# A change to a kernel

A Trainium2 kernel in Tile for eight cores. Each change is traced through the code before it is run; then its result is given, and at the end why.

## The inputs

From the reference program:

~~~python
kernel_name = 'mk_flamingo_gated_d1_seqx_r4_c88f54'
~~~

The reference program's inputs, by name, type and shape, before any split over the cores:

~~~text
x: bfloat16 [32, 112, 256]
ctx_1024: bfloat16 [32, 375, 256]
g_xattn: bfloat16 [1]
g_ffn: bfloat16 [1]
L0_xattn_Wq: bfloat16 [256, 256]
L0_xattn_bq: bfloat16 [256]
L0_xattn_Wk: bfloat16 [256, 256]
L0_xattn_bk: bfloat16 [256]
L0_xattn_Wv: bfloat16 [256, 256]
L0_xattn_bv: bfloat16 [256]
L0_xattn_Wo: bfloat16 [256, 256]
L0_xattn_bo: bfloat16 [256]
L0_xattn_w1: bfloat16 [64, 3]
L0_xattn_b1: bfloat16 [64]
L0_xattn_w2: bfloat16 [64, 64]
L0_xattn_b2: bfloat16 [64]
L0_xattn_w3: bfloat16 [1, 64]
L0_xattn_b3: bfloat16 [1]
L0_ffn_w_gate: bfloat16 [1024, 256]
L0_ffn_w_up: bfloat16 [1024, 256]
L0_ffn_w_down: bfloat16 [256, 1024]
~~~

## The kernel

This version passes the check below.

~~~python
import math
from contextlib import ExitStack
from concourse import mybir
from concourse.kernels.custom_comms.mesh import tile_mesh_allgather_device
AF = mybir.ActivationFunctionType
OP = mybir.AluOpType
AX = mybir.AxisListType
ET = mybir.EngineType
F32 = mybir.dt.float32
F16 = mybir.dt.float16
BF = mybir.dt.bfloat16
CORES = ("core_a", "core_b", "hbm")
GROUPS = [list(range(8))]
B, S, K, D, H, DK, G = 4, 112, 375, 256, 16, 16, 4
KP = 125
MAGIC = 1536.0
LOG_T_MIN, LOG_T_MAX = math.log(0.1), math.log(10.0)
LAG = 8
def input_shard_spec():
    return {
        "x": (CORES, None, None),
        "ctx_1024": (CORES, None, None),
        "L0_ffn_w_gate": (CORES, None),
        "L0_ffn_w_up": (CORES, None),
        "L0_ffn_w_down": (None, CORES),
    }
def kernel(tc, ins, outs):
    nc = tc.nc
    act = nc.scalar.activation
    ve, pe, gp = nc.vector, nc.tensor, nc.gpsimd
    out = outs[0]
    x_d, ctx_d = ins["x"], ins["ctx_1024"]
    with ExitStack() as es:
        cst = es.enter_context(tc.sbuf_pool(name="cst", bufs=1))
        rot = es.enter_context(tc.sbuf_pool(name="rot", bufs=2))
        sml = es.enter_context(tc.sbuf_pool(name="sml", bufs=4))
        psS = es.enter_context(tc.psum_pool(name="psS", bufs=1))
        psT = es.enter_context(tc.psum_pool(name="psT", bufs=3))
        psM = es.enter_context(tc.psum_pool(name="psM", bufs=3))
        es.enter_context(tc.manual_schedule(engines={ET.PE, ET.DVE, ET.Activation, ET.Pool}))
        def pm(shape=(128, 512), dt=F32):
            return psM.tile(list(shape), dt, name="pm", tag="pm")
        xs = cst.tile([S, B, D], BF, name="xs")
        cx = cst.tile([128, B, 3, D], BF, name="cx")
        w_sb = {n: cst.tile([128, 2, D], BF, name="w" + n) for n in ("Wq", "Wk", "Wv", "Wo")}
        def ldw(eng, n):
            eng.dma_start(out=w_sb[n][:], in_=ins["L0_xattn_" + n][:, :].rearrange("(a p) d -> p a d", p=128))
        def ldc(b):
            nc.sync.dma_start(out=cx[0:KP, b], in_=ctx_d[b, :, :].rearrange("(p t) d -> p t d", t=3))
        R_OFF = {}
        off = 0
        for n, sz in (("bq", 256), ("bk", 256), ("bv", 256), ("bo", 256), ("w1", 192), ("w3", 64),
                      ("b1", 64), ("b2", 64), ("b3", 1), ("gx", 1), ("gf", 1)):
            R_OFF[n] = (off, sz)
            off += sz
        rows = cst.tile([1, off + 1], BF, name="rows")
        def rw(n, a=0, e=None):
            o, sz = R_OFF[n]
            return rows[0:1, o + a:o + (sz if e is None else e)]
        warm = cst.tile([1, 2], F32, name="warm")
        ldc(0)
        ldw(nc.scalar, "Wk")
        for n in ("bk", "bq"):
            nc.scalar.dma_start(out=rw(n), in_=ins["L0_xattn_" + n][:].rearrange("(o f) -> o f", o=1))
        nc.sync.dma_start(out=xs[:, 0], in_=x_d[0, :, :])
        ldw(nc.sync, "Wq")
        ve.memset(warm[:], 0.0)
        act(warm[:, 0:1], warm[:, 1:2], AF.Exp)
        nc.sync.dma_start(out=xs[:, 1:B], in_=x_d[1:B, :, :].rearrange("b t d -> t b d"))
        ldc(1)
        ldw(nc.sync, "Wv")
        for n in ("bv", "bo", "b1", "b2", "b3"):
            nc.sync.dma_start(out=rw(n), in_=ins["L0_xattn_" + n][:].rearrange("(o f) -> o f", o=1))
        nc.sync.dma_start(out=rw("w1"), in_=ins["L0_xattn_w1"][:, :].flatten().rearrange("(o f) -> o f", o=1))
        nc.sync.dma_start(out=rw("w3"), in_=ins["L0_xattn_w3"][:, :])
        nc.sync.dma_start(out=rw("gx"), in_=ins["g_xattn"][:].rearrange("(o f) -> o f", o=1))
        nc.sync.dma_start(out=rw("gf"), in_=ins["g_ffn"][:].rearrange("(o f) -> o f", o=1))
        w2s = cst.tile([64, 64], BF, name="w2s")
        nc.sync.dma_start(out=w2s[:], in_=ins["L0_xattn_w2"][:, :])
        ldw(nc.sync, "Wo")
        fw = cst.tile([128, 3, D], BF, name="fw")
        nc.sync.dma_start(out=fw[:, 0, :], in_=ins["L0_ffn_w_gate"][:, :])
        nc.sync.dma_start(out=fw[:, 1, :], in_=ins["L0_ffn_w_up"][:, :])
        nc.sync.dma_start(out=fw[:, 2, :].rearrange("p (a f) -> p a f", a=2),
                          in_=ins["L0_ffn_w_down"][:, :].rearrange("(a p) f -> p a f", p=128))
        ldc(2)
        ldc(3)
        idn = cst.tile([128, 128], BF, name="idn")
        gp.memset(idn[:], 0.0)
        gp.affine_select(out=idn[:], in_=idn[:], compare_op=OP.not_equal, fill=1.0, base=0,
                         pattern=[[-1, 128]], channel_multiplier=1)
        wqT = cst.tile([128, 2, G, 4, 32], BF, name="wqT")
        wkT = cst.tile([128, 2, G, 4, 32], BF, name="wkT")
        ve.memset(wkT[:].rearrange("p a g j r -> p (a g j r)").bitcast(F32), 0.0)
        ve.memset(wqT[:].rearrange("p a g j r -> p (a g j r)").bitcast(F32), 0.0)
        mhalf = cst.tile([128, 4], F32, name="mhalf")
        gp.memset(mhalf[:], -0.5)
        pbq = cst.tile([1, 2, G, 4, 32], BF, name="pbq")
        ve.memset(pbq[:], 0.0)
        ve.memset(pbq[:, 1, :, :, 0:1], 1.0)
        ones_r = cst.tile([1, 128], BF, name="ones_r")
        ve.memset(ones_r[:], 1.0)
        ones_k = cst.tile([128, 1], BF, name="ones_k")
        ve.memset(ones_k[:], 1.0)
        idx = cst.tile([128, 113], BF, name="idx")
        gp.tensor_copy(idx[0:S, 0:S], idn[0:S, 0:S])
        gp.memset(idx[0:S, S:S + 1], 1.0)
        hm = cst.tile([128, 4], F32, name="hm")
        gp.memset(hm[:], 1.0 / K)
        gp.affine_select(out=hm[:], in_=hm[:], compare_op=OP.is_ge, fill=0.0, base=0,
                         pattern=[[-32, 4]], channel_multiplier=1)
        gp.affine_select(out=hm[:], in_=hm[:], compare_op=OP.is_ge, fill=0.0, base=31,
                         pattern=[[32, 4]], channel_multiplier=-1)
        QT = cst.tile([128, B, G, 128], BF, name="QT")
        KT_ = cst.tile([128, B, G, 384], BF, name="KT")
        Mx = cst.tile([S, B, G, 4, 32], BF, name="Mx")
        V = cst.tile([128, B, 3, H, 17], BF, name="V")
        gp.memset(QT[:, :, :, S + 1:128], 0.0)
        gp.memset(KT_[:, :, :, K:384], 0.0)
        xn = cst.tile([S, B, D], BF, name="xn")
        st = cst.tile([S, B, 6], F32, name="st")
        mv = cst.tile([S, B, 2], F32, name="mv")
        rs = cst.tile([S, B], F32, name="rs")
        def ln1(b):
            ve.bn_stats(st[:, b, :], xs[:, b, :])
            ve.bn_aggr(mv[:, b, :], st[:, b, :])
        def ln1r(b):
            gp.tensor_scalar(rs[:, b:b + 1], mv[:, b, 1:2], 1e-5, None, OP.add)
            gp.tensor_tensor(rs[:, b:b + 1], rs[:, b:b + 1], mhalf[0:S, 0:1], OP.pow)
        def ln1n(b):
            ve.tensor_scalar(xn[:, b, :], xs[:, b, :], mv[:, b, 0:1], rs[:, b:b + 1], OP.subtract, OP.mult)
        wvT = cst.tile([128, 2, D], BF, name="wvT")
        woT = cst.tile([128, 2, D], BF, name="woT")
        wT = {"Wq": wqT, "Wk": wkT, "Wv": wvT, "Wo": woT}
        def w_tr(n):
            p = pm((128, 2, 256), BF)
            for kt in range(2):
                for ob in range(2):
                    pe.transpose(p[:, kt, ob * 128:ob * 128 + 128], w_sb[n][:, ob, kt * 128:kt * 128 + 128], idn[:])
            return p
        def pad_view(w):
            return w[:].rearrange("p a g j r -> p a (g j) r")[:, :, :, 1:17]
        cTs = [cst.tile([128, 2, K], BF, name=f"cT{i}") for i in range(2)]
        def c_tr(b):
            p = pm((128, 2, 3, 126), BF)
            for a in range(2):
                for t in range(3):
                    pe.transpose(p[:, a, t, 0:KP], cx[0:KP, b, t, a * 128:a * 128 + 128], idn[0:KP, 0:KP])
            return p
        ksum = cst.tile([128, B, G], F32, name="ksum")
        qsum = cst.tile([128, B, G], F32, name="qsum")
        a0 = cst.tile([128, B, G, 4], BF, name="a0")
        cb = cst.tile([128, 24], F32, name="cb")
        xT_ = [cst.tile([128, 2, 113], BF, name=f"xT{i}") for i in range(2)]
        def x_tr(b):
            p = pm((128, 2, 113))
            for a in range(2):
                pe.matmul(p[:, a, :], lhsT=xn[:, b, a * 128:a * 128 + 128], rhs=idx[0:S, :], start=True, stop=True)
            return p
        def k_proj(b, g):
            pk = pm((128, K))
            cT = cTs[b % 2]
            for a in range(2):
                pe.matmul(pk[:], lhsT=wkT[:, a, g].rearrange("p j r -> p (j r)"), rhs=cT[:, a, :],
                          start=(a == 0), stop=(a == 1))
            act(KT_[:, b, g, 0:K], pk[:], AF.Identity, bias=cb[:, 4 + g:5 + g], accum_out=ksum[:, b, g:g + 1])
        def q_proj(b):
            pq = pm((128, G, 113))
            for g in range(G):
                for a in range(2):
                    pe.matmul(pq[:, g, :], lhsT=wqT[:, a, g].rearrange("p j r -> p (j r)"), rhs=xT_[b % 2][:, a, :],
                              start=(a == 0), stop=(a == 1))
            ve.tensor_tensor(QT[:, b, :, 0:113], pq[:], cb[:, 0:4].unsqueeze(2).to_broadcast([128, G, 113]), OP.add)
        def v_proj(b, t):
            pv = pm((128, 256))
            for a in range(2):
                pe.matmul(pv[0:KP, :], lhsT=cTs[b % 2][:, a, t * KP:t * KP + KP], rhs=wvT[:, a, :], start=(a == 0), stop=(a == 1))
            act(V[0:KP, b, t, :, 1:17], pv[0:KP, :].rearrange("p (h d) -> p h d", d=16), AF.Copy)
        def means(b):
            gp.tensor_tensor(qsum[:, b, :], QT[:, b, :, S], cb[:, 16:20], OP.add)
            gp.tensor_tensor(qsum[:, b, :], qsum[:, b, :], ksum[:, b, :], OP.mult)
            gp.tensor_tensor(a0[:, b], qsum[:, b, :].unsqueeze(2).to_broadcast([128, G, 4]),
                             hm[:].unsqueeze(1).to_broadcast([128, G, 4]), OP.mult)
        def project(b):
            ln1(b)
            ln1r(b)
            yield
            p = c_tr(b)
            ve.tensor_copy(cTs[b % 2][:].rearrange("p a (t k) -> p a t k", t=3), p[:, :, :, 0:KP])
            yield
            ln1n(b)
            yield
            yield
            k_proj(b, 0)
            yield
            p = x_tr(b)
            act(xT_[b % 2][:], p[:], AF.Copy)
            yield
            k_proj(b, 1)
            yield
            q_proj(b)
            yield
            k_proj(b, 2)
            yield
            k_proj(b, 3)
            yield
            for t in range(3):
                v_proj(b, t)
                yield
            means(b)
            xcb(b)
        ln1(0)
        p = w_tr("Wk")
        act(pad_view(wkT), p[:].rearrange("p a (h d) -> p a h d", d=16), AF.Copy)
        ln1r(0)
        p = c_tr(0)
        ve.tensor_copy(cTs[0][:].rearrange("p a (t k) -> p a t k", t=3), p[:, :, :, 0:KP])
        for i, n in enumerate(("bq", "bk")):
            gp.tensor_copy(pbq[:, i].rearrange("o g j r -> o (g j) r")[:, :, 1:17],
                           rw(n).rearrange("o (h d) -> o h d", d=16))
        p = w_tr("Wq")
        ve.tensor_copy(pad_view(wqT), p[:].rearrange("p a (h d) -> p a h d", d=16))
        ln1n(0)
        pb = pm((128, 16))
        for i in range(2):
            for g in range(G):
                pe.matmul(pb[:, i * 4 + g:i * 4 + g + 1], lhsT=pbq[0:1, i, g].rearrange("o j r -> o (j r)"),
                          rhs=ones_r[0:1, 0:1], start=True, stop=True)
        ve.tensor_copy(cb[:, 0:8], pb[:, 0:8])
        ve.tensor_scalar(cb[:, 16:20], cb[:, 0:4], float(S - 1), None, OP.mult)
        k_proj(0, 0)
        p = x_tr(0)
        ve.tensor_copy(xT_[0][:], p[:])
        k_proj(0, 1)
        q_proj(0)
        gp.memset(Mx[:].rearrange("p b g j r -> p (b g j r)").bitcast(F32), 0.0)
        gp.memset(V[:, :, :, :, 0], 1.0)
        E1 = [cst.tile([128, 4, 3, 128], BF, name=f"e1_{i}") for i in range(3)]
        E2 = [cst.tile([128, 4, 3, 128], BF, name=f"e2_{i}") for i in range(2)]
        EA = [cst.tile([128, 4, 3, 128], BF, name=f"ea_{i}") for i in range(3)]
        for t in E1 + E2 + EA:
            gp.memset(t[:, :, :, S:128], 0.0)
        idh = cst.tile([128, 128], F16, name="idh")
        gp.tensor_copy(idh[:], idn[:])
        ones_f = cst.tile([128, 128], F32, name="ones_f")
        gp.memset(ones_f[:], 1.0)
        mag = cst.tile([128, 2], F32, name="mag")
        gp.memset(mag[:, 0:1], MAGIC)
        mone = cst.tile([64, 16], F32, name="mone")
        gp.memset(mone[:], -1.0)
        gp.memset(mag[:, 1:2], -MAGIC)
        xc = cst.tile([S, B, D], F32, name="xc")
        cv = cst.tile([S, 256], F32, name="cv")
        tg = cst.tile([128, 2], F32, name="tg")
        w1b = cst.tile([128, 3, 64], BF, name="w1b")
        w3b = cst.tile([64, 128], BF, name="w3b")
        w2T = cst.tile([64, 64], BF, name="w2T")
        bvb = cst.tile([128, 2, S], BF, name="bvb")
        def xcb(b):
            gp.tensor_tensor(xc[:, b, :], xs[:, b, :], cv[:], OP.add)
        def rest_of_setup():
            k_proj(0, 2)
            yield
            k_proj(0, 3)
            yield
            p = w_tr("Wv")
            act(wvT[:], p[:], AF.Copy)
            yield
            for t in range(3):
                v_proj(0, t)
                yield
            p = w_tr("Wo")
            act(woT[:], p[:], AF.Copy)
            yield
            pb = pm((128, 512))
            for a in range(2):
                pe.matmul(pb[:, a:1 + a], lhsT=rw("bv", a * 128, a * 128 + 128), rhs=ones_r[0:1, 0:1], start=True, stop=True)
            pe.matmul(pb[0:64, 2:3], lhsT=rw("b1"), rhs=ones_r[0:1, 0:1], start=True, stop=True)
            pe.matmul(pb[0:64, 3:4], lhsT=rw("b2"), rhs=ones_r[0:1, 0:1], start=True, stop=True)
            w1r = rw("w1").rearrange("o (d f) -> o f d", f=3)
            pe.matmul(pb[0:64, 4:5], lhsT=w1r[:, 2, :], rhs=ones_r[0:1, 0:1], start=True, stop=True)
            o0 = R_OFF["b3"][0]
            pe.matmul(pb[:, 5:8], lhsT=ones_r[0:1, :], rhs=rows[0:1, o0:o0 + 3], start=True, stop=True)
            pe.matmul(pb[:, 16:208], lhsT=ones_r[0:1, :], rhs=rw("w1"), start=True, stop=True)
            pe.matmul(pb[0:64, 208:336], lhsT=rw("w3"), rhs=ones_r[0:1, :], start=True, stop=True)
            ve.tensor_copy(cb[:, 8:10], pb[:, 0:2])
            ve.tensor_copy(cb[0:64, 10:13], pb[0:64, 2:5])
            ve.tensor_copy(cb[:, 13:16], pb[:, 5:8])
            pw1 = pb[:, 16:208].rearrange("p (d f) -> p f d", f=3)
            ve.tensor_copy(w1b[:, 0, :], pw1[:, 0, :])
            ve.tensor_scalar(w1b[:, 1, :], pw1[:, 1, :], -1.0, None, OP.mult)
            ve.tensor_scalar(w1b[:, 2, :], pw1[:, 2, :], 4.0 / (K - 1), None, OP.mult)
            ve.tensor_copy(w3b[:], pb[0:64, 208:336])
            yield
            p2 = pm((64, 64), BF)
            pe.transpose(p2[:], w2s[:], idn[0:64, 0:64])
            ve.tensor_copy(w2T[:], p2[:])
            gp.tensor_scalar(cb[0:64, 20:21], cb[0:64, 12:13], -1.0 / (K * (K - 1)), None, OP.mult)
            gp.tensor_tensor(cb[0:64, 20:21], cb[0:64, 20:21], cb[0:64, 10:11], OP.add)
            gp.tensor_scalar(cb[0:64, 20:21], cb[0:64, 20:21], 4.0 * S, None, OP.mult)
            act(tg[:], cb[:, 14:16], AF.Tanh)
            ve.tensor_copy(bvb[:], cb[:, 8:10].unsqueeze(2).to_broadcast([128, 2, S]))
            yield
            pc = pm((S, 256))
            for a in range(2):
                pe.matmul(pc[:], lhsT=bvb[:, a, :], rhs=woT[:, a, :], start=(a == 0), stop=False)
            pe.matmul(pc[:], lhsT=ones_r[0:1, 0:S], rhs=rw("bo"), start=False, stop=True)
            ve.tensor_scalar(cv[:], pc[:], tg[0:S, 0:1], None, OP.mult)
            yield
            means(0)
            xcb(0)
        asum = cst.tile([128, 4], F32, name="asum")
        allsum = cst.tile([128, 8, 4], F32, name="allsum")
        tsum = cst.tile([128, 4], F32, name="tsum")
        wa = cst.tile([128, 4], F32, name="wa")
        wth = cst.tile([128, 2, 4], F32, name="wth")
        wq3 = cst.tile([128, 768], BF, name="wq3")
        wn3 = cst.tile([128, 3, 256], BF, name="wn3")
        wt3 = cst.tile([128, 3, 256], BF, name="wt3")
        wall = cst.tile([128, 8, 768], BF, name="wall")
        def ffn_weights():
            ve.memset(asum[:, 3:4], 0.0)
            ve.tensor_reduce(asum[:, 0:3], fw[:], AX.X, OP.add, apply_absolute_value=True)
            yield
            tile_mesh_allgather_device(tc, allsum[:], asum[:], "R p f -> S p R f", replica_groups=GROUPS)
            for _ in range(12):
                yield
            ve.tensor_reduce(tsum[:], allsum[:].rearrange("p r f -> p f r"), AX.X, OP.add)
            pt = pm((128, 4))
            pe.matmul(pt[:], lhsT=ones_f[:], rhs=tsum[:], start=True, stop=True)
            yield
            ve.tensor_scalar(wa[:], pt[:], 1.0 / 262144.0, 1e-5, OP.mult, OP.max)
            ve.tensor_scalar(wth[:, 0, :], wa[:], 0.5, None, OP.mult)
            ve.tensor_scalar(wth[:, 1, :], wa[:], -0.5, None, OP.mult)
            yield
            for k in range(3):
                ve.tensor_scalar(wn3[:, k], fw[:, k], wth[:, 1, k:k + 1], None, OP.is_lt)
                ve.scalar_tensor_tensor(wt3[:, k], fw[:, k], wth[:, 0, k:k + 1], wn3[:, k], OP.is_gt, OP.subtract)
                yield
            pw = pm((128, 768), BF)
            for k in range(3):
                for a in range(2):
                    pe.transpose(pw[:, k * 256 + a * 128:k * 256 + a * 128 + 128], wt3[:, k, a * 128:a * 128 + 128], idn[:])
            act(wq3[:], pw[:], AF.Copy)
            yield
            tile_mesh_allgather_device(tc, wall[:], wq3[:], "R p f -> S p R f", replica_groups=GROUPS)
        QA = cst.tile([128, B, G, S], BF, name="QA")
        Q2 = cst.tile([128, B, G, S], BF, name="Q2")
        vstat = cst.tile([S, B, H], BF, name="vstat")
        def s_half(u, half):
            b, g = divmod(u, G)
            ps = psS.tile([128, 2, 512], F32, name="s", tag="s")
            for jj in range(2):
                j = 2 * half + jj
                pe.matmul(ps[:, jj, 0:K], lhsT=QT[32 * j:32 * j + 32, b, g, :], rhs=KT_[32 * j:32 * j + 32, b, g, 0:K],
                          start=True, stop=True)
            ve.tensor_reduce(Mx[:, b, g, 2 * half:2 * half + 2, 0], ps[0:S, :, 0:K], AX.X, OP.max, negate=True)
        def m_tr(u):
            b, g = divmod(u, G)
            p = pm((128, S))
            pe.matmul(p[:], lhsT=Mx[:, b, g].rearrange("p j r -> p (j r)"), rhs=idn[0:S, 0:S], start=True, stop=True)
            ve.tensor_tensor(QA[:, b, g, :], p[:], QT[:, b, g, 0:S], OP.add)
        def t_all(src, u, dst, scale):
            b, g = divmod(u, G)
            for j in range(4):
                p = psT.tile([128, 3, S], F32, name="t", tag="t")
                for t in range(3):
                    pe.matmul(p[:, t, :], lhsT=KT_[32 * j:32 * j + 32, b, g, t * KP:t * KP + 128],
                              rhs=src[32 * j:32 * j + 32, b, g, :], start=True, stop=True)
                act(dst[:, j, :, 0:S], p[:], AF.Exp, scale=scale)
        def square(u, half):
            e1, e2 = E1[u % 3], E2[u % 2]
            eng = gp if half == 0 else ve
            sl = slice(2 * half, 2 * half + 2)
            eng.tensor_tensor(e2[:, sl, :, 0:S], e1[:, sl, :, 0:S], e1[:, sl, :, 0:S], OP.mult)
        def sums_av(u, v):
            p = pm((128, 4, 20))
            if u is not None:
                bu, gu = divmod(u, G)
                for i, e in enumerate((E1[u % 3], E2[u % 2])):
                    for j in range(4):
                        for t in range(3):
                            c = 18 * i
                            pe.matmul(p[:, j, c:c + 1], lhsT=e[0:KP, j, t, :], rhs=ones_k[0:KP], start=(t == 0), stop=(t == 2))
            if v is not None:
                bv, gv = divmod(v, G)
                ea = EA[v % 3]
                for j in range(4):
                    for t in range(3):
                        pe.matmul(p[:, j, 1:18], lhsT=ea[0:KP, j, t, :], rhs=V[0:KP, bv, t, 4 * gv + j, :], start=(t == 0), stop=(t == 2))
            r = sml.tile([S, 4, 2], F32, name="sr")
            lo, hi = (0 if u is not None else 1), (2 if v is not None else 1)
            ve.reciprocal(r[:, :, lo:hi], p[0:S, :, lo:hi])
            return p, r
        def sums_av_post(u, v, p, r):
            if u is not None:
                bu, gu = divmod(u, G)
                r2 = sml.tile([S, 4], F32, name="sr2")
                ve.tensor_tensor(r2[:], p[0:S, :, 18], r[:, :, 0], OP.mult)
                gp.tensor_tensor(vstat[:, bu, 4 * gu:4 * gu + 4], r2[:], r[:, :, 0], OP.mult)
            if v is not None:
                bv, gv = divmod(v, G)
                ve.tensor_tensor(ob_[bv % 2][:, 64 * gv:64 * gv + 64].rearrange("p (j d) -> p j d", d=16), p[0:S, :, 2:18],
                                 r[:, :, 1].unsqueeze(2).to_broadcast([S, 4, 16]), OP.mult)
        AS = [0.254829592, -0.284496736, 1.421413741, -1.453152027, 1.061405429]
        def gelu(p, bias, sc, o):
            t_ = lambda n: sml.tile([64, 16], F32, name=n)
            z, ax, tt, e, sq, acc, m = (t_(n) for n in ("gz", "gax", "gtt", "ge", "gsq", "gacc", "gm"))
            if sc == 1.0:
                ve.tensor_scalar(z[:], p[:], 1.0 / (4.0 * S), bias, OP.mult, OP.add)
            else:
                ve.tensor_scalar(z[:], p[:], bias, None, OP.add)
            yield
            ve.scalar_tensor_tensor(ax[:], z[:], -1.0, z[:], OP.mult, OP.max)
            yield
            ve.tensor_scalar(tt[:], ax[:], 0.3275911 / math.sqrt(2.0) / sc, 1.0, OP.mult, OP.add)
            ve.tensor_tensor(sq[:], ax[:], ax[:], OP.mult)
            act(e[:], sq[:], AF.Exp, scale=-0.5 / (sc * sc))
            yield
            ve.reciprocal(tt[:], tt[:])
            ve.tensor_scalar(acc[:], tt[:], AS[4], None, OP.mult)
            yield
            ve.scalar_tensor_tensor(acc[:], acc[:], AS[3], tt[:], OP.add, OP.mult)
            ve.scalar_tensor_tensor(m[:], ax[:], -0.5, e[:], OP.mult, OP.mult)
            ve.scalar_tensor_tensor(acc[:], acc[:], AS[2], tt[:], OP.add, OP.mult)
            yield
            ve.scalar_tensor_tensor(acc[:], acc[:], AS[1], tt[:], OP.add, OP.mult)
            ve.scalar_tensor_tensor(acc[:], acc[:], AS[0], tt[:], OP.add, OP.mult)
            yield
            ve.tensor_tensor(acc[:], acc[:], m[:], OP.mult)
            ve.scalar_tensor_tensor(o[:], z[:], 0.0, acc[:], OP.max, OP.add)
            yield
        def gelu_p(p, bias, sc, o):
            t_ = lambda n: sml.tile([64, 16], F32, name=n)
            z, m0, ax, tt, e, sq, acc = (t_(n) for n in ("gz", "gm", "gax", "gtt", "ge", "gsq", "gacc"))
            if sc == 1.0:
                ve.tensor_scalar(z[:], p[:], 1.0 / (4.0 * S), bias, OP.mult, OP.add)
            else:
                ve.tensor_scalar(z[:], p[:], bias, None, OP.add)
            gp.tensor_tensor(sq[:], z[:], z[:], OP.mult)
            gp.tensor_scalar(m0[:], z[:], 0.0, None, OP.max)
            gp.tensor_scalar(ax[:], m0[:], 2.0, None, OP.mult)
            gp.tensor_tensor(ax[:], ax[:], z[:], OP.subtract)
            gp.tensor_scalar(tt[:], ax[:], 0.3275911 / math.sqrt(2.0) / sc, 1.0, OP.mult, OP.add)
            gp.tensor_tensor(tt[:], tt[:], mone[:], OP.pow)
            yield
            yield
            act(e[:], sq[:], AF.Exp, scale=-0.5 / (sc * sc))
            gp.tensor_scalar(acc[:], tt[:], -0.5 * AS[4], -0.5 * AS[3], OP.mult, OP.add)
            for c in (AS[2], AS[1], AS[0]):
                gp.tensor_tensor(acc[:], acc[:], tt[:], OP.mult)
                gp.tensor_scalar(acc[:], acc[:], -0.5 * c, None, OP.add)
            gp.tensor_tensor(tt[:], tt[:], ax[:], OP.mult)
            yield
            gp.tensor_tensor(acc[:], acc[:], tt[:], OP.mult)
            gp.tensor_tensor(acc[:], acc[:], e[:], OP.mult)
            gp.tensor_tensor(o[:], m0[:], acc[:], OP.add)
            yield
            yield
        def mlp(b):
            p = pm((64, 16))
            pe.matmul(p[:], lhsT=w1b[:, 0, :], rhs=a0[:, b].rearrange("p g j -> p (g j)"), start=True, stop=False)
            pe.matmul(p[:], lhsT=w1b[0:S, 1, :], rhs=Mx[:, b, :, :, 0].rearrange("p g j -> p (g j)"), start=False, stop=False)
            pe.matmul(p[:], lhsT=w1b[0:S, 2, :], rhs=vstat[:, b, :], start=False, stop=True)
            h1 = sml.tile([64, 16], BF, name="gh")
            gl = gelu if b == B - 1 else gelu_p
            yield from gl(p, cb[0:64, 20:21], 4.0 * S, h1)
            yield
            p = pm((64, 16))
            pe.matmul(p[:], lhsT=w2T[:], rhs=h1[:], start=True, stop=True)
            h2 = sml.tile([64, 16], BF, name="gh")
            yield from gl(p, cb[0:64, 11:12], 1.0, h2)
            yield
            p = pm((128, G))
            h2v = h2[:].rearrange("p (g j) -> p j g", j=4)
            for j in range(4):
                pe.matmul(p[32 * j:32 * j + 32, :], lhsT=w3b[:, 32 * j:32 * j + 32], rhs=h2v[:, j, :], start=True, stop=True,
                          tile_position=(0, 32 * j))
            lt = sml.tile([128, G], F32, name="lt")
            ve.tensor_scalar(lt[:], p[:], cb[:, 13:14], LOG_T_MIN, OP.add, OP.max)
            ve.tensor_scalar(lt[:], lt[:], LOG_T_MAX, None, OP.min)
            c = sml.tile([128, G], F32, name="c")
            act(c[:], lt[:], AF.Exp, scale=-1.0)
            yield
            ve.scalar_tensor_tensor(Q2[:, b], QA[:, b], 0.5, c[:].unsqueeze(2).to_broadcast([128, G, S]), OP.mult, OP.mult)
        ob_ = [cst.tile([S, D], BF, name=f"ob{i}") for i in range(2)]
        yall = cst.tile([S, B, 8, D], BF, name="yall")
        def ffn(b):
            o = ob_[b % 2]
            p = pm((128, 2, S), BF)
            for a in range(2):
                pe.transpose(p[:, a, :], o[:, a * 128:a * 128 + 128], idn[0:S, 0:S])
            oT = rot.tile([128, 2, S], BF, name="oT")
            act(oT[:], p[:], AF.Copy)
            yield
            p = pm((S, 256))
            for a in range(2):
                pe.matmul(p[:], lhsT=oT[:, a, :], rhs=woT[:, a, :], start=(a == 0), stop=(a == 1))
            x1 = rot.tile([S, D], F32, name="x1")
            ve.scalar_tensor_tensor(x1[:], p[:], tg[0:S, 0:1], xc[:, b, :], OP.mult, OP.add)
            yield
            s_ = sml.tile([S, 6], F32, name="fs")
            m_ = sml.tile([S, 2], F32, name="fm")
            ve.bn_stats(s_[:], x1[:])
            ve.bn_aggr(m_[:], s_[:])
            r_ = sml.tile([S, 1], F32, name="r_")
            gp.tensor_scalar(r_[:], m_[:, 1:2], 1e-5, None, OP.add)
            gp.tensor_tensor(r_[:], r_[:], mhalf[0:S, 0:1], OP.pow)
            xm = rot.tile([S, D], F32, name="xm")
            ve.tensor_scalar(xm[:], x1[:], m_[:, 0:1], None, OP.subtract)
            yield
            am = sml.tile([S, 1], F32, name="am")
            ve.tensor_reduce(am[:], xm[:], AX.X, OP.max, apply_absolute_value=True)
            yield
            a1 = sml.tile([S, 1], F32, name="a1")
            ve.tensor_scalar(a1[:], am[:], r_[:], 1e-5, OP.mult, OP.max)
            ia = sml.tile([S, 1], F32, name="ia")
            ve.reciprocal(ia[:], a1[:])
            f1 = sml.tile([S, 1], F32, name="f1")
            ve.tensor_scalar(f1[:], ia[:], r_[:], 127.0, OP.mult, OP.mult)
            ths = sml.tile([S, 1], F32, name="ths")
            kap = sml.tile([S, 1], F32, name="kap")
            gp.tensor_scalar(ths[:], a1[:], wa[0:S, 0:1], 0.5 / 127.0, OP.mult, OP.mult)
            gp.tensor_scalar(kap[:], a1[:], wa[0:S, 1:2], 1.0 / 127.0, OP.mult, OP.mult)
            gp.tensor_tensor(kap[:], kap[:], ths[:], OP.mult)
            yield
            xq = rot.tile([S, D], F16, name="xq")
            ve.tensor_scalar(xq[:], xm[:], f1[:], MAGIC, OP.mult, OP.add)
            yield
            p = pm((128, 2, S), F16)
            for a in range(2):
                pe.transpose(p[:, a, :], xq[:, a * 128:a * 128 + 128], idh[0:S, 0:S])
            xqT = rot.tile([128, 2, S], BF, name="xqT")
            act(xqT[:], p[:], AF.Identity, bias=mag[:, 1:2])
            yield
            h = rot.tile([S, 1024], F32, name="h")
            hx = sml.tile([S, 2], F32, name="hx")
            yield
            for c in range(4):
                cs = slice(256 * c, 256 * c + 256)
                p = pm((S, 2, 256))
                for k in range(2):
                    for a in range(2):
                        pe.matmul(p[:, k, :], lhsT=xqT[:, a, :],
                                  rhs=wall[:, 2 * c:2 * c + 2, 256 * k + 128 * a:256 * k + 128 * a + 128],
                                  start=(a == 0), stop=(a == 1))
                th = rot.tile([S, 256], F32, name="th")
                act(th[:], p[:, 0, :], AF.Tanh, scale=ths[:])
                yield
                hg = rot.tile([S, 256], F32, name="hg")
                ve.scalar_tensor_tensor(hg[:], th[:], 1.0, p[:, 0, :], OP.add, OP.mult)
                ve.tensor_tensor(h[:, cs], hg[:], p[:, 1, :], OP.mult)
                if c % 2:
                    ve.tensor_reduce(hx[:, c // 2:c // 2 + 1], h[:, 256 * c - 256:256 * c + 256], AX.X, OP.max, apply_absolute_value=True)
            yield
            a2 = sml.tile([S, 1], F32, name="a2")
            ve.tensor_scalar(a2[:], hx[:, 0:1], hx[:, 1:2], kap[:], OP.max, OP.mult)
            ve.tensor_scalar(a2[:], a2[:], 1e-5, None, OP.max)
            ia2 = sml.tile([S, 1], F32, name="ia2")
            ve.reciprocal(ia2[:], a2[:])
            f2 = sml.tile([S, 1], F32, name="f2")
            ve.tensor_scalar(f2[:], ia2[:], kap[:], 127.0, OP.mult, OP.mult)
            dd = sml.tile([S, 1], F32, name="dd")
            gp.tensor_scalar(dd[:], a2[:], wa[0:S, 2:3], 1.0 / 127.0, OP.mult, OP.mult)
            gp.tensor_tensor(dd[:], dd[:], tg[0:S, 1:2], OP.mult)
            yield
            hq = rot.tile([S, 1024], F16, name="hq")
            if b == B - 1:
                ve.tensor_scalar(hq[:, 0:512], h[:, 0:512], f2[:], MAGIC, OP.mult, OP.add)
            else:
                act(hq[:, 0:512], h[:, 0:512], AF.Identity, scale=f2[:], bias=mag[0:S, 0:1])
            yield
            act(hq[:, 512:1024], h[:, 512:1024], AF.Identity, scale=f2[:], bias=mag[0:S, 0:1])
            yield
            hT = rot.tile([128, 8, S], BF, name="hT")
            for c in range(2):
                p = pm((128, 4, S), F16)
                for k in range(4):
                    kk = 4 * c + k
                    pe.transpose(p[:, k, :], hq[:, 128 * kk:128 * kk + 128], idh[0:S, 0:S])
                if c == 0 and b == B - 1:
                    ve.tensor_scalar(hT[:, 0:4, :], p[:], MAGIC, None, OP.subtract)
                else:
                    act(hT[:, 4 * c:4 * c + 4, :], p[:], AF.Identity, bias=mag[:, 1:2])
                yield
            p = pm((S, 256))
            for k in range(8):
                pe.matmul(p[:], lhsT=hT[:, k, :], rhs=wall[:, k, 512:768], start=(k == 0), stop=(k == 7))
            y = rot.tile([S, D], BF, name="y")
            ve.scalar_tensor_tensor(y[:], p[:], dd[:], x1[:], OP.mult, OP.add)
            tile_mesh_allgather_device(tc, yall[:, b], y[:], "R p f -> S p R f", replica_groups=GROUPS)
            nc.sync.dma_start(out=out[:, :, :].rearrange("(r b) t d -> b t r d", b=B)[b], in_=yall[:, b])
        chains = []
        NU = B * G
        def tick():
            for c in list(chains):
                if next(c, 0) == 0:
                    chains.remove(c)
        for u in range(NU + LAG + 1):
            v = u - LAG
            if u == 0:
                chains.append(rest_of_setup())
            if u < NU and u % G == 1 and u // G + 1 < B:
                chains.append(project(u // G + 1))
            if u == 3:
                chains.append(ffn_weights())
            in_ = lambda i: 0 <= i < NU
            if in_(u):
                s_half(u, 0)
            if in_(u - 1):
                t_all(QA, u - 1, E1[(u - 1) % 3], 0.25)
                square(u - 1, 0)
            tick()
            pu, pv = (u - 2 if in_(u - 2) else None), (v - 1 if in_(v - 1) else None)
            if pu is not None or pv is not None:
                pp = sums_av(pu, pv)
            tick()
            if pu is not None or pv is not None:
                sums_av_post(pu, pv, *pp)
            if pu is not None and pu % G == G - 1:
                chains.append(mlp(pu // G))
            if pv is not None and pv % G == G - 1:
                chains.append(ffn(pv // G))
            tick()
            if in_(u):
                s_half(u, 1)
            if in_(v):
                t_all(Q2, v, EA[v % 3], 1.0)
            if in_(u - 1):
                square(u - 1, 1)
            tick()
            tick()
            if in_(u):
                m_tr(u)
            tick()
        while chains:
            tick()
~~~

## The check

Each version is built for the chip and then run in the instruction-level simulator with its race detector on. The run must end, and the outputs must be finite and agree with the reference within bounds. A version can fail by a data race, a semaphore race, a deadlock, NaN or inf, wrong values, a read of memory that it has not written, or a refusal by the build. The simulator fills memory that was never written with NaN and refuses most reads of bytes that still belong to an earlier tile. Tile gives a tile its slot at its first write; tiles of one tag take their slots in the order in which the code first writes them, while other ready work may be reordered; a deadlock over slots is found when the kernel is built.

## Change 1, to the kernel above

~~~diff
--- before.py
+++ after.py
@@ -35,8 +35,8 @@
         rot = es.enter_context(tc.sbuf_pool(name="rot", bufs=2))
         sml = es.enter_context(tc.sbuf_pool(name="sml", bufs=4))
         psS = es.enter_context(tc.psum_pool(name="psS", bufs=1))
-        psT = es.enter_context(tc.psum_pool(name="psT", bufs=3))
-        psM = es.enter_context(tc.psum_pool(name="psM", bufs=3))
+        psT = es.enter_context(tc.psum_pool(name="psT", bufs=2))
+        psM = es.enter_context(tc.psum_pool(name="psM", bufs=2))
         es.enter_context(tc.manual_schedule(engines={ET.PE, ET.DVE, ET.Activation, ET.Pool}))
         def pm(shape=(128, 512), dt=F32):
             return psM.tile(list(shape), dt, name="pm", tag="pm")
@@ -360,17 +360,19 @@
             p = pm((128, S))
             pe.matmul(p[:], lhsT=Mx[:, b, g].rearrange("p j r -> p (j r)"), rhs=idn[0:S, 0:S], start=True, stop=True)
             ve.tensor_tensor(QA[:, b, g, :], p[:], QT[:, b, g, 0:S], OP.add)
-        def t_all(src, u, dst, scale):
+        def t_all(src, u, dst, scale, halves):
             b, g = divmod(u, G)
-            for j in range(4):
-                p = psT.tile([128, 3, S], F32, name="t", tag="t")
+            for half in halves:
+                p = psT.tile([128, 2, 512], F32, name="t", tag="t")
                 for t in range(3):
-                    pe.matmul(p[:, t, :], lhsT=KT_[32 * j:32 * j + 32, b, g, t * KP:t * KP + 128],
-                              rhs=src[32 * j:32 * j + 32, b, g, :], start=True, stop=True)
-                act(dst[:, j, :, 0:S], p[:], AF.Exp, scale=scale)
+                    for jj in range(2):
+                        j = 2 * half + jj
+                        pe.matmul(p[:, jj, t * S:t * S + S], lhsT=KT_[32 * j:32 * j + 32, b, g, t * KP:t * KP + 128],
+                                  rhs=src[32 * j:32 * j + 32, b, g, :], start=True, stop=True)
+                act(dst[:, 2 * half:2 * half + 2, :, 0:S], p[:, :, 0:3 * S].rearrange("p h (t q) -> p h t q", t=3), AF.Exp, scale=scale)
         def square(u, half):
             e1, e2 = E1[u % 3], E2[u % 2]
-            eng = gp if half == 0 else ve
+            eng = gp if half == 1 else ve
             sl = slice(2 * half, 2 * half + 2)
             eng.tensor_tensor(e2[:, sl, :, 0:S], e1[:, sl, :, 0:S], e1[:, sl, :, 0:S], OP.mult)
         def sums_av(u, v):
@@ -608,15 +610,13 @@
             if in_(u):
                 s_half(u, 0)
             if in_(u - 1):
-                t_all(QA, u - 1, E1[(u - 1) % 3], 0.25)
-                square(u - 1, 0)
+                t_all(QA, u - 1, E1[(u - 1) % 3], 0.25, (1, 0))
+                square(u - 1, 1)
             tick()
             pu, pv = (u - 2 if in_(u - 2) else None), (v - 1 if in_(v - 1) else None)
             if pu is not None or pv is not None:
-                pp = sums_av(pu, pv)
+                sums_av_post(pu, pv, *sums_av(pu, pv))
             tick()
-            if pu is not None or pv is not None:
-                sums_av_post(pu, pv, *pp)
             if pu is not None and pu % G == G - 1:
                 chains.append(mlp(pu // G))
             if pv is not None and pv % G == G - 1:
@@ -625,9 +625,9 @@
             if in_(u):
                 s_half(u, 1)
             if in_(v):
-                t_all(Q2, v, EA[v % 3], 1.0)
+                t_all(Q2, v, EA[v % 3], 1.0, (0, 1))
             if in_(u - 1):
-                square(u - 1, 1)
+                square(u - 1, 0)
             tick()
             tick()
             if in_(u):
~~~

### Trace

1. The hunks, in order.
 - Pools: `psT` and `psM` both go from `bufs=3` to `bufs=2`.
 - `t_all`: takes `halves`; tile becomes `[128, 2, 512]` F32 with tag "t"; matmul loop is t outer, jj inner; one `act` evacuates two heads. `square`: GpSimd now takes half 1 and VectorE half 0.
 - Loop, early part: `t_all(QA, ...)` with `(1, 0)`, then `square(u - 1, 1)`.
 - Loop, sums: `sums_av_post` runs directly on the result of `sums_av`, before the second `tick()`.
 - Loop, late part: `t_all(Q2, ...)` with `(0, 1)`, then `square(u - 1, 0)`.

2. PSUM space. Tag "s" is `[128, 2, 512]` F32, 4 KiB, one slot. Tag "t" is now 4 KiB, two slots, 8 KiB. Tag "pm" has at most 2 KiB per tile (`pm((128, 512))`; `(S, 2, 256)` F32 is 2048 B; `(128, 768)` BF is 1536 B), two slots, 4 KiB. The total is 16 KiB, eight banks, which is exactly what exists per partition. Before it was 4 + 6 + 6 = 16 KiB. It fits.

3. Bank placement inside `t_all`. `p[:, jj, t * S:t * S + S]` starts at jj·2048 B; t = 2 ends at column 336, below 512. Each matmul output of 112 columns therefore stays within one bank. Every one has `start=True, stop=True`; the Trainium skill says such a start clears written-bits over the bank, not data, so the columns of t = 0 survive t = 1 and t = 2. No group accumulates, so cleared bits cost nothing.

4. Do two row tiles write one bank at once? Head j sits on partitions 32j to 32j+31. For half 0, j = 0 goes only to bank 0 of the tile and j = 1 only to bank 1. For half 1, j = 2 and j = 3 go to a tile of their own, with j = 2 in its bank 0. The two live tiles are in different slots. A later tile in the same slot writes bank 0 with another row tile, but only after the `act` that read the earlier tile, and that `act` needed all six matmuls. The loop `for t ... for jj` alternates banks 0, 1, 0, 1, 0, 1, so adjacent matmuls of different row tiles never share a bank.

5. The operands of the new `act`. Input `p[:, :, 0:3 * S]` rearranged is [128, 2, 3, 112] with steps 512, 112, 1. Output `dst[:, 2h:2h+2, :, 0:S]` is [128, 2, 3, 112] with steps 384, 128, 1. The shapes agree, and element (h, t, q) is head 2·half+h, block t, as before. The instruction reads two banks; the Trainium skill allows one instruction to read several PSUM banks, and `s_half` already reduces `ps[0:S, :, 0:K]` over two. Input is PSUM, output is bf16 in SBUF: legal. lhsT for t = 2 covers columns 250 to 377 of 384, where `KT_[..., K:384]` is zeroed.

6. Coverage of heads. `(1, 0)` and `(0, 1)` each name both halves. Step u squares half 1 of E1[(u-1)%3] early, on GpSimd, after both halves of exp have been written in code order; half 0 follows later on VectorE. Both are SBUF operands, so GpSimd is legal. `sums_av(u-2)` at step u uses E2[(u-2)%2], while the early square writes E2[(u-1)%2]. At u = 2 this is E2[0] read and E2[1] written; at u = 3, E2[1] is read and E2[0] is written after its reads at u = 2. Each half is squared exactly once per unit.

7. Moving `sums_av_post`. It writes `vstat` for unit u-2 and `ob_` for v-1. `mlp(pu // G)` and `ffn(pv // G)` are still appended after it. Could the earlier `ob_` write overtake an older reader? `ob_[bv % 2]` is read by `ffn(b)` in its first run only, and the buffer is next written two batches later. That is closed by `ob_[b % 2]` and the eight steps between.

8. Can two "pm" slots deadlock? The engines follow code order, so the question is whether any third "pm" tile is first written, in code order, while two earlier ones still await a read. Most users read before the next yield: `c_tr`, `x_tr`, `k_proj`, `q_proj`, `v_proj`, `w_tr`, `m_tr`, the `pb`/`pc` blocks, and `mlp`, where z is formed from p before the gelu's first yield. `sums_av` used to keep its tile across a tick; it no longer does. Two holders remain: `pt` in `ffn_weights`, and p in the `for c in range(4)` loop of `ffn`.

9. `pt` by hand. `ffn_weights` first runs at u = 3, tick 1. Runs 2 to 13 end on the twelve yields; run 14 allocates `pt` at u = 5, tick 2. `project(2)`, appended at u = 5, is later in the list and in tick 2 does `c_tr`, taking the other slot and copying it out at once. The next tick starts with run 15, which reads `pt`. `mlp(0)` follows it in the list. Two slots are enough, even if slots are handed out in strict rotation.

10. `ffn(0)` by hand. It is appended at u = 12 before tick 3. Run 9 (c = 0) falls at u = 13 tick 5, run 10 at tick 6, runs 11 to 13 at u = 14 ticks 1 to 3. Between runs 9 and 10 only `m_tr` takes a slot; between 10 and 11 none; between 11 and 12 only `sums_av`, now fully read before tick 2; between 12 and 13 none. Each run reads the old p before allocating the next. `mlp(2)`, started at u = 13 tick 3, allocates again in its run 7, u = 14 tick 3, after `ffn` run 13 in that tick. `ffn(1)` repeats this at u = 17 and 18, with `mlp(3)` allocating second at u = 18 tick 5, past the loop.

11. Can both holders be alive together? `ffn_weights` is done with `pt` at u = 5, `ffn(0)` starts at u = 12. One `ffn` lasts about 19 runs against 24 ticks between appends, so two do not overlap; `ffn(3)` at u = 24 drains alone.

12. "t" tiles: each is written, then read by its `act`, before the next is named, so two slots cannot block. The lag for `Q2` is unchanged, since the number of ticks per step is still six.

13. Weighing: the riskiest change is two "pm" slots beside a tile held across a tick; `sums_av_post(pu, pv, *sums_av(pu, pv))` closes it, because that tile no longer spans one. The new two-bank tile is closed by `p[:, jj, ...]`, one bank per row tile. No fault was found; the forecast is a pass.

Verdict before the run: it passes the check (chance of passing: 92 in 100).

### Result

The version passed the check.

## Why change 1 passed

A near version deadlocked:

~~~text
concourse.bass_interp.DeadlockException: Deadlock detected!
Tile pm_710 (needed by I-711, InstMatmult from kernel.py::148) is waiting for a slot of tag 'pm' (without tag= or offset=, a tile's tag is its name) of pool 'psM' (bufs=2); all of that tag's slots are held by pm_680, pm_708.
If the tiles on a line above must be live at the same time, raise bufs= for their tag or give some of them another tag.
Core 0, ins I-712, InstMatmult from kernel.py::148 deadlocked waiting for instruction I-711, InstMatmult from kernel.py::148 to start in instruction I-712
[cut]
~~~

From that version to this one:

~~~diff
--- before.py
+++ after.py
@@ -616,8 +616,6 @@
             pu, pv = (u - 2 if in_(u - 2) else None), (v - 1 if in_(v - 1) else None)
             if pu is not None or pv is not None:
-                pp = sums_av(pu, pv)
+                sums_av_post(pu, pv, *sums_av(pu, pv))
             tick()
-            if pu is not None or pv is not None:
-                sums_av_post(pu, pv, *pp)
             if pu is not None and pu % G == G - 1:
                 chains.append(mlp(pu // G))
~~~

The riskiest place is u = 5, tick 2. There `ffn_weights` takes `pt = pm((128, 4))` and yields before reading it, and `project(2)`, later in `chains`, then calls `c_tr` for another "pm" tile. With `bufs=2` these two fill the pool.

The version holds because `sums_av_post(pu, pv, *sums_av(pu, pv))` places the last read of the sums tile before that tick.

The near version read it for the last time only after the tick. Its message fits this point: `kernel.py::148` is the `pe.transpose` line of `c_tr`, and pm_680 is the sums tile, with 24 matmuls behind it. pm_708 is `pt`, with a single matmul before pm_710, and pm_710 is `c_tr`'s tile, whose first transpose is I-711. I-712, the next transpose, waits behind it.

VectorE's copy of the `c_tr` tile stands in code order before `sums_av_post`, the only remaining reader of pm_680. PE therefore waits for a slot that VectorE frees only after PE's own output.

The rule comes from the message: a tile needing a slot waits while all of its tag's slots are held. The original kernel had three slots for the same three tiles. The remaining tile held across ticks, in `for c in range(4)` of `ffn`, is read before its next allocation.

The trace in hindsight. The forecast was right. Step 9 decided it: it named `pt` at u = 5, tick 2 with `c_tr` taking the other slot, and step 8 noted that `sums_av` no longer keeps a tile across a tick. The near version's message fits that trio.

Step 7 is false where it says "the eight steps between": `ob_[0]` is last written with pv = 3 at u = 12 and next written with pv = 8 at u = 17, five steps. The conclusion there stands.

The pass settles the slot doubt of steps 8 to 12 for the build; bank behaviour on the chip was not run.

To carry over. When a PSUM pool loses a slot, list at each tick every tile of that tag still unread across a yield or a `tick()`, including those of chains that run in the same tick. Check that the total, plus the next allocation, fits `bufs`.
